# A change to a kernel

A Trainium2 kernel in raw Bass. Each change is traced through the code before it is run; then its result is given, and at the end why.

## The inputs

The reference program's inputs, by name, type and shape:

~~~text
L0_attn_hidden_states: float32 [4, 1024, 256]
L0_attn_cons_vec: float32 [16]
L0_attn_Wq: float32 [256, 256]
L0_attn_bq: float32 [256]
L0_attn_Wk: float32 [256, 256]
L0_attn_bk: float32 [256]
L0_attn_Wv: float32 [256, 256]
L0_attn_bv: float32 [256]
L0_attn_cg_W: float32 [256, 16]
L0_attn_cg_b: float32 [16]
L0_attn_am_W: float32 [16, 16]
L0_attn_am_b: float32 [16]
L0_attn_ca_Win: float32 [256, 768]
L0_attn_ca_bin: float32 [768]
L0_attn_ca_Wout: float32 [256, 256]
L0_attn_ca_bout: float32 [256]
L0_attn_mc_Win: float32 [256, 768]
L0_attn_mc_bin: float32 [768]
L0_attn_mc_Wout: float32 [256, 256]
L0_attn_mc_bout: float32 [256]
L0_attn_Wo: float32 [256, 256]
L0_attn_bo: float32 [256]
L0_ffn_router_w: float32 [256, 8]
L0_ffn_router_b: float32 [8]
L0_ffn_we_gate: float32 [8, 256, 256]
L0_ffn_we_up: float32 [8, 256, 256]
L0_ffn_we_down: float32 [8, 256, 256]
L1_attn_Wq: float32 [256, 256]
L1_attn_Wk: float32 [256, 256]
L1_attn_Wv: float32 [256, 256]
L1_attn_Wo: float32 [256, 256]
L1_attn_alpha_raw: float32 [1, 16, 1, 1]
L1_attn_beta_raw: float32 [1, 16, 1, 1]
L1_ffn_gate_w: float32 [16, 256]
L1_ffn_Wg: float32 [16, 1024, 256]
L1_ffn_Wu: float32 [16, 1024, 256]
L1_ffn_Wd: float32 [16, 256, 1024]
L1_ffn_Sg: float32 [512, 256]
L1_ffn_Su: float32 [512, 256]
L1_ffn_Sd: float32 [256, 512]
~~~

## The kernel

This version passes the check below. Parts that the changes do not touch are left out, as marked.

~~~python
import concourse.bass as bass
from concourse import mybir
from contextlib import ExitStack
F32 = mybir.dt.float32
BF16 = mybir.dt.bfloat16
I32 = mybir.dt.int32
ALU = mybir.AluOpType
ACT = mybir.ActivationFunctionType
AX = mybir.AxisListType
P = 128
B, T, D = 4, 1024, 256
N = B * T
KD = D // P
CH = 512
NCH = N // CH
TT = CH // P
H16, HD16 = 16, 16
# ... lines 18 to 29 left out
        self.sem, self.names, self.n, self.at = sem, list(names), len(names), 0
# ... lines 31 to 35 left out
    def wait(self, eng, i, name, back=0, alone=False):
        eng.wait_ge(self.sem, self.value(i, name, back))
        if alone:
            apart(eng, self.passed)
# ... lines 40 to 48 left out
class Count:
    def __init__(self, sem):
        self.sem, self.base = sem, 0
    def wait(self, eng, value):
        eng.wait_ge(self.sem, self.base + value)
    def up(self, ins, by=1):
        return ins.then_inc(self.sem, by)
    def start(self, eng, by):
        eng.sem_inc(self.sem, by)
class Moves:
    def __init__(self, sem, n=1, credit=1):
        self.sem, self.n, self.credit = sem, n, credit
    def start(self, eng):
        eng.sem_inc(self.sem, 16 * self.n)
    def wait(self, eng, i, back=0):
        eng.wait_ge(self.sem, (i + (1 + self.credit - back)) * (16 * self.n))
    def done(self, dma):
        return dma.then_inc(self.sem, 16)
class Order:
    def __init__(self, sem, names, passed):
        self.sem, self.passed, self.at = sem, passed, 0
# ... lines 70 to 75 left out
    def wait(self, eng, name, alone=False):
        eng.wait_ge(self.sem, self.value[name])
        if alone:
            apart(eng, self.passed)
class Stage:
# ... lines 81 to 83 left out
    def sb(self, name, shape, dt=F32):
        return self.ctx.enter_context(self.nc.sbuf_tensor(f"{self.name}_{name}", shape, dt))
    def ps(self, name, shape, dt=F32):
        return self.ctx.enter_context(self.nc.psum_tensor(f"{self.name}_{name}", shape, dt))
    def kept(self, name):
        return self.nc.alloc_semaphore(f"{self.name}_{name}")
    def sem(self, name):
        sem = self.lent["free"].pop(0) if self.lent["free"] else self.kept(name)
        self.sems.append(sem)
        return sem
    def steps(self, name, names):
        return Steps(self.sem(name), names, self.passed)
    def moves(self, name, n=1, credit=1, kept=False):
        return Moves((self.kept if kept else self.sem)(name), n, credit)
# ... lines 98 to 109 left out
def rows(w):
    return w.rearrange("(k p) n -> p k n", p=P)
def column(v):
    return v.rearrange("(k p) -> p k", p=P)
# ... lines 114 to 117 left out
def load_all(eng, pairs, sem):
    for dst, src in pairs:
        eng.dma_start(dst, src, allow_slow_non_contiguous=True).then_inc(sem, 16)
    return 16 * len(pairs)
def fill_identity(nc, pool, ident, made, before=0):
    nc.gpsimd.memset(ident, 0.0).then_inc(made, 1)
    pool.wait_ge(made, before + 1)
    nc.gpsimd.affine_select(out=ident, in_=ident, compare_op=ALU.not_equal, fill=1.0, base=0,
                            pattern=[[-1, P]], channel_multiplier=1).then_inc(made, 1)
# ... lines 127 to 142 left out
def project_hidden(nc, io, scr):
    with ExitStack() as ctx:
        st = Stage(nc, ctx, "proj", scr)
        T_KINDS = ("mod", "q", "k", "q2", "k2")
        PARTS = {"q": 3, "k": 3}
        WHOLE = ("q2", "k2")
        w = {x: st.sb("w_" + x, [P, KD, D]) for x in T_KINDS}
        wv = st.sb("wv", [P, KD, 2 * D])
# ... lines 151 to 161 left out
        v1, v2 = st.sb("v1", [P, TT, H16, 32]), st.sb("v2", [P, TT, D])
# ... lines 163 to 169 left out
        for job in jobs:
            dve_names += [("narrow", *job)] * (job[1] == "v") + [job] * (job[1] not in on_act)
            dve_names += split_names(job, PARTS[job[1]]) if job[1] in PARTS else []
        mm = st.steps("mm", jobs)
        act_s = st.steps("act", [x for x in jobs if x[1] in on_act])
# ... lines 175 to 182 stand in the diff
        block = st.block()
        ca, cab = io["L0_attn_ca_Win"], io["L0_attn_ca_bin"]
        weights = [[(am[:], io["am_W16"]), (cons[:], io["L0_attn_cons_vec"].rearrange("(p a) -> p a", a=1)),
                    (modbias["cgb"][:], io["cg_b16"].unsqueeze(0)), (modbias["amb"][:], io["am_b16"].unsqueeze(0)), (w["mod"][:], rows(io["cg_W16"]))],
                   [(w["q"][:], rows(io["L0_attn_Wq"])), (w["k"][:], rows(io["L0_attn_Wk"])),
                    (bias["q"][:], column(io["L0_attn_bq"])), (bias["k"][:], column(io["L0_attn_bk"]))],
                   [(w["q2"][:], rows(ca)[:, :, 0:D]), (w["k2"][:], rows(ca)[:, :, D:2 * D]),
                   (wv[:, :, 0:D], rows(io["L0_attn_Wv"])), (wv[:, :, D:2 * D], rows(ca)[:, :, 2 * D:3 * D]),
                   (bias["q2"][:], column(cab[0:D])), (bias["k2"][:], column(cab[D:2 * D])),
                   (bv[:, 0:D], io["L0_attn_bv"].partition_broadcast(P)),
# ... lines 193 to 198 stand in the diff
                load_all(sp, weights[n], s_w[n])
            for s in stored.values():
                s.start(sp)
            with sp.Fori(0, NCH // 2) as i:
                for j in range(2):
                    here = slice(j * CH, (j + 1) * CH)
                    for kind, n in PARTS.items():
# ... lines 206 to 209 left out
                    for kind in WHOLE:
                        act_s.wait(sp, i, (j, kind, KD - 1), alone=True)
                        stored[kind, j].done(sp.dma_start(rows(scr[kind][bass.ds(i * D, D), here]), whole[kind][j][:]))
                    dve_s.wait(sp, i, (j, *LAST))
# ... lines 214 to 221 stand in the diff
            have(pe, 0)
# ... lines 223 to 244 left out
        def _(act):
# ... lines 246 to 249 left out
            with act.Fori(0, NCH // 2) as i:
                for n, job in enumerate(jobs):
# ... lines 252 to 264 left out
                    else:
                        if (j, m) == (0, 0):
                            have(act, 1)
                        dve_s.wait(act, i, split_names((1 - j, kind, m), PARTS[kind])[-1], back=1 - j)
# ... lines 269 to 320 left out
def load_heads(eng, to, parts, numbers, g, sem):
    for e in range(2):
        rows_at = (0, 16, 32, 48, 64, 80) if e == 0 else (64, 80, 96, 112, 0, 16)
        for at, n in zip(rows_at, numbers):
            heads = parts[n, g * 64:(g + 1) * 64, :].rearrange("(jj e r) n -> e r jj n", e=2, r=HD16)[e]
            eng.dma_start(to[at:at + HD16, 2 * e:2 * e + 2, :], heads).then_inc(sem, 16)
def quad_attention(nc, scr, name, parts_q, parts_k, v, out, ahead):
    GROUPS, KT, HALF, Q = H16, T // P, 2, 4
    HALVES = GROUPS * HALF
# ... lines 330 to 334 left out
    with ExitStack() as ctx:
        st = Stage(nc, ctx, name, scr)
# ... lines 337 to 354 left out
        s_made, s_set = st.sem("made"), st.sem("set")
        s_const = [st.sem(f"const{s}") for s in range(SLOTS)]
        s_load = [st.sem(f"load{s}") for s in range(SLOTS)]
        s_ahead = st.sem("loaded_ahead")
        s_max, s_red, s_low, s_shift = st.sem("maxima_scored"), st.sem("reduced"), st.sem("lowest"), st.sem("shift_ready")
        s_turn, s_copied = st.sem("shift_turned"), st.sem("shift_copied")
        s_placed = [st.kept(f"shift_placed{s}") for s in range(2)]
# ... lines 362 to 368 stand in the diff
        turns = {g * KT + TURN_AT: g + 1 for g in range(HALVES - 1)}
# ... lines 370 to 375 left out
        bank_of = {x: n % RING for n, x in enumerate(users)}
# ... lines 377 to 382 stand in the diff
                s = g % SLOTS
# ... lines 384 to 388 left out
            def store(h):
                sp.wait_ge(s_res, h + 1)
                g = h // 2
                for j in range(Q):
                    sp.dma_start(out[g * 64 + j * HD16:g * 64 + (j + 1) * HD16, h % 2 * CH:(h % 2 + 1) * CH], res[h % 2][32 * j:32 * j + HD16, :])\
# ... lines 394 to 399 stand in the diff
                    sp.wait_ge(s_val, (g + 1) * HALF * KT)
                    load(g + SLOTS)
# ... lines 402 to 409 stand in the diff
            def ring_free(x):
# ... lines 411 to 441 left out
            def values(u):
                g, h, half, t = split(u)
                pe.wait_ge(s_exp, 2 * u + 2)
                if t == 0 and h:
                    pe.wait_ge(s_got, h)
# ... lines 447 to 470 left out
        def _(act):
# ... lines 472 to 476 left out
            def acc_out(h):
                act.wait_ge(s_val, (h + 1) * KT)
                if h >= 2:
                    act.wait_ge(s_res, h - 1)
                nc.scalar.activation(got[h % 2][:], acc[:], ACT.Copy).then_inc(s_got, 1)
# ... lines 482 to 495 left out
        def _(dve):
# ... lines 497 to 505 left out
            def make_shift(h):
# ... lines 507 to 509 left out
                to = shift[h % 2][:].rearrange("p t (e c) -> p t e c", e=2)[:, :, :, 32:36].rearrange("p t e (j c) -> p t e j c", c=2)
# ... lines 511 to 513 left out
                V.tensor_copy(to[:, :, :, :, 0], least[h % 2][:]).then_inc(s_low, 1)
                dve.wait_ge(s_low, 2 * h + 2)
                V.tensor_tensor(to[:, :, :, :, 1], least[h % 2][:], to[:, :, :, :, 0], ALU.subtract).then_inc(s_shift, 1)
# ... lines 517 to 535 left out
        def _(pool):
# ... lines 537 to 561 left out
            for h in range(HALVES):
                pool.wait_ge(s_got, h + 1)
# ... lines 564 to 571 left out
                if h:
                    pool.wait_ge(s_res, h)
                pool.dma_start(scr["turned"].rearrange("(x c) -> x c", c=16), rec[:]).then_inc(s_back, 16)
                pool.wait_ge(s_back, 16 * (h + 1))
                for j in range(Q):
                    pool.dma_start(inv[32 * j:32 * j + HD16, :], scr["turned"][j * CH:(j + 1) * CH].unsqueeze(0).broadcast_to([HD16, CH])).then_inc(s_inv, 16)
                pool.wait_ge(s_inv, 16 * Q * (h + 1))
                if h >= 2:
                    stored(pool, h - 2)
                G.tensor_tensor(res[h % 2][:], got[h % 2][:], inv[:], ALU.mult).then_inc(s_res, 1)
def pair_attention(nc, scr, name, q, k, v, out, ahead):
    PAIRS, KT, HALF = B * 2, T // P, 2
    HALVES = PAIRS * HALF
# ... lines 585 to 588 left out
    with ExitStack() as ctx:
        st = Stage(nc, ctx, name, scr)
# ... lines 591 to 613 left out
        s_made, s_set = st.sem("made"), st.sem("set")
        s_load = [st.sem(f"load{s}") for s in range(SLOTS)]
        s_ahead = st.sem("loaded_ahead")
        s_max, s_red, s_low, s_shift = st.sem("maxima_scored"), st.sem("reduced"), st.sem("lowest"), st.sem("shift_ready")
        s_turn, s_placed = st.sem("shift_turned"), st.sem("shift_placed")
# ... lines 619 to 625 stand in the diff
        unit = lambda u: (u // 16, u // KT, u // KT % HALF, u % KT)
        split_at = lambda p: 1 if p < 2 else KT * HALF * (p - 2) + 8
        def loaded(eng, p):
            if p:
                eng.wait_ge(s_load[p % SLOTS], (p // SLOTS + (p % SLOTS > 0)) * 16 * NL)
# ... lines 631 to 636 stand in the diff
                s, r = p % SLOTS, slice(p * P, (p + 1) * P)
# ... lines 638 to 641 left out
                sp.dma_start(vs[s][:], v[p // 2 * T:(p // 2 + 1) * T, p % 2 * P:(p % 2 + 1) * P].rearrange("(t p) c -> p t c", p=P)).then_inc(s_load[s], 16)
# ... lines 643 to 655 stand in the diff
            def maxima(m):
# ... lines 657 to 700 left out
            def values(u):
                p, g, h, t = unit(u)
                pe.wait_ge(s_exp, u + 1)
                if t == 0 and g:
                    pe.wait_ge(s_got, g)
# ... lines 706 to 708 left out
            def sum_keys(g):
                pe.wait_ge(s_add, (g + 1) * (KT - 1))
                pe.wait_ge(s_placed, min(g + 2, HALVES))
# ... lines 712 to 736 left out
        def _(act):
# ... lines 738 to 742 left out
            def sums_out(g):
                act.wait_ge(s_tot, g + 1)
                if g:
                    act.wait_ge(s_inv, g * PIECES)
                nc.scalar.activation(sums[:], aux[:], ACT.Copy).then_inc(s_sum, 1)
            def acc_out(g):
                act.wait_ge(s_val, (g + 1) * KT)
                if g:
                    act.wait_ge(s_res, g)
                nc.scalar.activation(got[:], acc[:], ACT.Copy).then_inc(s_got, 1)
# ... lines 753 to 782 left out
        def _(dve):
# ... lines 784 to 793 left out
            def make_shift(g):
# ... lines 795 to 797 left out
                to = shift[g % 2][:].rearrange("p t (a c) -> p t a c", a=2)
# ... lines 799 to 801 left out
                V.tensor_tensor(to[:, :, :, 1], least[g % 2][:], to[:, :, :, 0], ALU.subtract).then_inc(s_shift, 1)
            def invert(g, piece):
                if piece == 0:
                    dve.wait_ge(s_sum, g + 1)
                    if g:
                        dve.wait_ge(s_res, g)
                cols = slice(piece * P, (piece + 1) * P)
                V.reciprocal(inv[:, cols], sums[:, cols]).then_inc(s_inv, 1)
# ... lines 810 to 836 left out
        def _(pool):
            G = nc.gpsimd
            fill_identity(nc, pool, ident[:], s_made)
            def norm(g):
                pool.wait_ge(s_inv, (g + 1) * PIECES)
                pool.wait_ge(s_got, g + 1)
                if g >= 2:
                    pool.wait_ge(s_st[g % 2], 16 * (g // 2))
                G.tensor_tensor(res[g % 2][:], got[:], inv[:], ALU.mult).then_inc(s_res, 1)
# ... lines 846 to 858 left out
def mix_and_project(nc, io, scr):
    with ExitStack() as ctx:
        st = Stage(nc, ctx, "mix", scr)
        WHOLE = ("q", "k")
# ... lines 863 to 865 left out
        share = st.sb("share", [P, KD, CH])
        mixed = [st.sb(f"mixed{j}", [P, KD, CH]) for j in range(2)]
        whole = {x: [st.sb(f"{x}_whole{j}", [P, KD, CH]) for j in range(2)] for x in WHOLE}
# ... lines 869 to 879 left out
        emptied = lambda job: dve_s if job[1] == "v" else act_s
# ... lines 881 to 886 stand in the diff
        LAST = kinds[-1]
        @block.sync
# ... lines 889 to 894 stand in the diff
                    dve_s.wait(sp, i, (j, "mix", KD - 1), alone=True)
                    if loads:
                        loaded[j].done(sp.dma_start(causal[j][:], rows(scr["ctx2"][bass.ds((i + 1) * D, D), here])))
                        loaded[j].done(sp.dma_start(plain[j][:], rows(scr["ctx1"][bass.ds((i + 1) * D, D), here])))
                    stored["mix"].done(sp.dma_start(rows(scr["mixed"][bass.ds(i * D, D), here]), mixed[j][:]))
                    for kind in WHOLE:
                        act_s.wait(sp, i, (j, kind, KD - 1), alone=True)
                        stored[kind, j].done(sp.dma_start(rows(scr[kind + "3"][bass.ds(i * D, D), here]), whole[kind][j][:]))
                    dve_s.wait(sp, i, (j, *LAST), alone=True)
                    stored["v"].done(sp.dma_start(scr["v3"][bass.ds(i * T + j * CH, CH), :].rearrange("(t p) n -> p t n", p=P), v[:]))
            with sp.Fori(0, B - 1) as i:
# ... lines 906 to 912 left out
            sp.wait_ge(s_ahead, 16 * len(ahead))
# ... lines 914 to 978 left out
        + [(j, "normed", t) for t in range(tiles)]
# ... lines 980 to 996 left out
def meta_output(nc, io, scr):
    with ExitStack() as ctx:
        st = Stage(nc, ctx, "close", scr)
# ... lines 1000 to 1005 left out
        kept = lambda k, t, cols=slice(0, D): kept_rows(scr, k)[:, t // 2, t % 2, cols]
        share = st.sb("share", [P, KD, CH])
# ... lines 1008 to 1017 left out
        for k in CHUNKS:
# ... lines 1019 to 1021 left out
            dve_names += by_token("normed", k) + mixes(k + 1)
        mm_names += routers(NCH - 1)
        act_names += routers(NCH - 1)
# ... lines 1025 to 1030 stand in the diff
        s_x = [st.sem(f"loaded_x{j}") for j in range(2)]
        s_st = [st.sem(f"stored{j}") for j in range(2)]
        block = st.block()
        @block.sync
        def _(sp):
            def load(k):
                i, here, j = k // 2, slice(k % 2 * CH, (k % 2 + 1) * CH), k % 2
                mm.wait(sp, ("mix", k - 2, KD - 1))
                dve_s.wait(sp, ("mix", k - 2, KD - 1))
                sp.dma_start(meta[j][:], rows(scr["ctx3"][i * D:(i + 1) * D, here])).then_inc(s_in[j], 16)
# ... lines 1041 to 1046 stand in the diff
                dve_s.wait(sp, ("normed", k, TT - 1))
                for m in range(2):
                    sp.dma_start(scr["x1"][k * CH + m * D:k * CH + (m + 1) * D, :].rearrange("(t p) n -> p t n", p=P), kept_rows(scr, k)[:, m]).then_inc(s_st[k % 2], 16)
            for j in range(2):
                sp.wait_ge(s_st[j], 16 * NCH)
# ... lines 1052 to 1062 left out
        def _(pe):
# ... lines 1064 to 1082 left out
            for k in CHUNKS:
# ... lines 1084 to 1096 left out
                dve_s.wait(pe, ("normed", k, TT - 1))
# ... lines 1098 to 1159 left out
                    dve_s.done(V.tensor_scalar(kept(k, t), y[j][:, t, :], mv[j][:, t, 0:1], inv[j][:, t:t + 1], ALU.subtract, ALU.mult), ("normed", k, t))
# ... lines 1161 to 1169 left out
def routed_experts(nc, io, scr):
    E, W = NE8, 2 * D
    NONE = 3e38
    G8 = 16
    with ExitStack() as ctx:
        st = Stage(nc, ctx, "top2", scr)
# ... lines 1176 to 1198 left out
        g0, late, g1, free, to = slot("g0"), slot("late"), slot("g1"), slot("free"), slot("to")
# ... lines 1200 to 1211 left out
        s_w, s_made, c_ = st.sem("weights"), st.sem("made"), st.sem("chain")
# ... lines 1213 to 1219 left out
        MADE = 13
# ... lines 1221 to 1260 left out
        def _(pe):
            flat = lambda a: a[:].rearrange("p t e -> p (t e)")
            pe.wait_ge(s_made, MADE)
# ... lines 1264 to 1306 left out
            pe.wait_ge(s_w, 16 * 3 * E)
# ... lines 1308 to 1351 left out
        def _(dve):
            V, tt = nc.vector, nc.vector.tensor_tensor
            n = [0]
            def step(ins):
                n[0] += 1
                ins.then_inc(c_, 1)
# ... lines 1358 to 1364 stand in the diff
            step(tt(rank[:], eq[:], by_expert(first[:]), ALU.mult))
# ... lines 1366 to 1384 left out
            step(V.tensor_scalar(den[:], ex[:], 1.0, None, ALU.add))
# ... lines 1386 to 1391 stand in the diff
            step(V.tensor_copy(end[0][:], tiles[:]))
# ... lines 1393 to 1404 left out
            dve.wait_ge(s_made, MADE)
# ... lines 1406 to 1426 left out
            V.tensor_copy(to_i[:], to[:]).then_inc(s_idx, 1)
# ... lines 1428 to 1442 left out
def add_routed(nc, io, scr):
    BUFFERS = 4
    with ExitStack() as ctx:
        st = Stage(nc, ctx, "blend", scr)
# ... lines 1447 to 1461 left out
            act_names += [("root", k + 1)] * (k + 1 < NCH) + [("new", k)] + (turns(k - 1) if k else [])
# ... lines 1463 to 1469 stand in the diff
        @block.sync
        def _(sp):
            def load(k):
                if k >= BUFFERS:
                    dve_s.wait(sp, ("summed", k - BUFFERS, TT - 1))
                for to, from_ in ((ya, scr["y2"][0:N]), (yb, scr["y2"][N:2 * N])):
                    sp.dma_start(to[k % BUFFERS][:], tokens(from_, k)).then_inc(s_loaded[k % BUFFERS], 16)
            for k in range(BUFFERS):
                load(k)
# ... lines 1479 to 1488 stand in the diff
        @block.tensor
# ... lines 1490 to 1500 left out
        def _(act):
# ... lines 1502 to 1510 left out
            for k in CHUNKS:
# ... lines 1512 to 1514 left out
                if k >= 2:
                    act.wait_ge(s_st[k % 2], 16 * (k // 2))
# ... lines 1517 to 1525 left out
        def _(dve):
            V = nc.vector
            def sum_and_measure(k):
                j = k % BUFFERS
                dve.wait_ge(s_loaded[j], 32 * (k // BUFFERS + 1))
                if k >= BUFFERS:
                    act_s.wait(dve, ("new", k - BUFFERS))
                share = lambda c, t: shares[:, c, k * TT + t:k * TT + t + 1]
# ... lines 1534 to 1557 left out
HH = 2
HP = H16 // HH
C64 = 64
NC64 = T // C64
SUB = 16
# ... lines 1563 to 1566 left out
def memory_projections(nc, io, scr):
    G, QUADS, TILES = N // GROUP, GROUP // CH, GROUP // P
    PAIR = 2 * HD16
    HALVES = 2
    BUFFERS = 3
# ... lines 1572 to 1583 stand in the diff
        q = two("q", [P, KD, CH])
        square = two("square", [P, 2, D])
        length2, length, bounded, inv = (two(n, [P, TT * H16]) for n in ("length2", "length", "bounded", "inv"))
        laid = st.sb("laid", [P, HH, GROUP])
        masked = two("masked", [P, HH, 2, P])
        dots = st.sb("dots", [P, BUFFERS, PIECES, H16, SUB])
        v = dots[:, 0:2].rearrange("p b s h j -> p (b s h j)").rearrange("p (x n) -> p x n", n=D)
        A = two("A", [P, SUB, H16, SUB])
# ... lines 1592 to 1645 left out
        for g in range(G):
            for i in STEPS:
                dve_names += [(x, g, i, part) for x in ("share", "rows") for part in range(HALVES)]
# ... lines 1649 to 1662 stand in the diff
        products = lambda from_, half: from_[:, half * 2 * P:(half + 1) * 2 * P].rearrange("p (o s j) -> p o s j", o=2, j=SUB)
        def lay(eng, g, t, pieces):
            for s in pieces:
                n = t * PIECES + s
                eng.dma_start(A[g][n:n + 1, :, :, :], dots[s * SUB:(s + 1) * SUB, buffer(g, t), s]).then_inc(s_laid[buffer(g, t)], 16)
# ... lines 1668 to 1675 stand in the diff
                for t in range(TILES):
# ... lines 1677 to 1680 left out
            dve_s.wait(sp, ("rows", 0, 1, 1))
            sp.dma_start(by_piece(scr["s4"][0:GROUP, :]), k[0][:]).then_inc(s_s, 16)
            for g in range(G):
                for c in range(QUADS):
                    act_s.wait(sp, ("q", g, c, KD - 1))
                    sp.dma_start(rows(scr["q4T"])[:, :, g * GROUP + c * CH:g * GROUP + (c + 1) * CH], q[c % 2][:]).then_inc(s_q[c % 2], 16)
# ... lines 1687 to 1690 left out
            for half in range(HH):
                sp.dma_start(carried["kT"][:, half], keys_of_chunk(scr, half, 0)).then_inc(s_slot, 16)
            for b in range(B):
                sp.dma_start(carried["v"][32 * b:32 * b + SUB, :, b % 2, :], rows_of_chunk(scr, "v4", b, 0)).then_inc(s_slot, 16)
            for first, behind in LAST_ROWS:
                dve_s.wait(sp, ("rows", 1, first if first else 1, 1))
                sp.dma_start(by_piece(scr["s4"][GROUP:2 * GROUP, :])[:, first:behind], k[1][:, first:behind]).then_inc(s_s, 16)
            sp.wait_ge(s_slot, 16 * (HH + B))
# ... lines 1699 to 1702 left out
        def _(pool):
            fill_identity(nc, pool, ident[:], s_made)
            fill_blocks(nc, pool, blocks[:], s_made, 2)
            nc.gpsimd.memset(carried["v"][:], 0.0).then_inc(s_blank, 1)
            nc.gpsimd.memset(carried["s"][:], 0.0).then_inc(s_blank, 1)
            pool.wait_ge(s_beta, 1)
            nc.gpsimd.tensor_scalar(carried["beta_row"][:].rearrange("p (h d) -> p h d", d=HD16), beta[:].unsqueeze(2).broadcast_to([P, H16, HD16]),
                                    2.0, None, ALU.mult)
            pool.wait_ge(s_share, 4)
            for g in range(G):
                act_s.wait(pool, ("kT", g, QUADS - 1, HH - 1))
                for t in range(TILES):
# ... lines 1715 to 1717 left out
                    pool_s.done(nc.gpsimd.tensor_tensor(masked[t % 2][:], here, share_of[:].unsqueeze(3).broadcast_to([P, HH, 2, P]), ALU.mult),
# ... lines 1719 to 1725 stand in the diff
                if (kind, g, c) == ("v", 0, 0):
                    pe.wait_ge(s_wide, 16 * 2)
# ... lines 1728 to 1731 left out
                if kind in ("k", "v"):
                    w = wk if kind == "k" else wv
# ... lines 1734 to 1753 left out
                                                        laid[r, half, c * P:(c + 1) * P], start=True, stop=True)
# ... lines 1755 to 1761 stand in the diff
            def turned_keys(g, c):
                for m in range(HH):
                    mm.wait(act, ("kT", g, c, m))
                    if g == 1 and (c, m) == (0, 0):
                        act.wait_ge(s_kT, 16)
                    to = every_16th(laid[:, m, :])[:, c * TT:(c + 1) * TT, :]
                    act_s.done(copy(to, bank[banks_of(("kT", g, c, m))[0]][:].rearrange("p (x s) -> p x s", s=P)), ("kT", g, c, m))
# ... lines 1769 to 1797 left out
            for j in range(BUFFERS):
                act.wait_ge(s_laid[j], 16 * PIECES * len(range(j, G * TILES, BUFFERS)))
# ... lines 1800 to 1813 left out
        def _(dve):
# ... lines 1815 to 1817 left out
            V.tensor_reduce(parity[:], blocks[:].rearrange("p (a b) -> p b a", b=2), AX.X, ALU.add).then_inc(s_share, 1)
            dve.wait_ge(s_share, 2)
            V.tensor_scalar(raw[:], raw[:], -0.5, None, ALU.mult).then_inc(s_share, 1)
            dve.wait_ge(s_share, 3)
            tt(share_of[:], raw[:].unsqueeze(2).broadcast_to([P, HH, 2]), parity[:].unsqueeze(1).broadcast_to([P, HH, 2]), ALU.mult).then_inc(s_share, 1)
# ... lines 1823 to 1856 left out
            for g in range(G):
                for j in range(BUFFERS):
                    dve.wait_ge(s_laid[j], 16 * PIECES * len(range(j, (g + 1) * TILES, BUFFERS)))
                if g == 0:
                    act_s.wait(dve, ("kT", 0, QUADS - 1, HH - 1))
                for i in STEPS:
                    heads = lambda part: slice(part * HP * HD16, (part + 1) * HP * HD16)
                    laid_out = lambda part: own[part][:, 0:i * HP * HD16].rearrange("p (r h e) -> p r h e", r=i, h=HP)
                    for part in range(HALVES):
                        if i + 1 < SUB:
                            dve_s.wait(dve, ("rows", g, i + 1, part))
                        elif g > 0:
                            dve_s.wait(dve, ("rows", g - 1, 1, part))
# ... lines 1870 to 1872 left out
                    for part in range(HALVES):
                        dve_s.wait(dve, ("share", g, i, part))
# ... lines 1875 to 1880 left out
def fill_blocks(nc, pool, blocks, made, before):
    G = nc.gpsimd
    G.memset(blocks, 1.0).then_inc(made, 1)
    pool.wait_ge(made, before + 1)
    G.affine_select(out=blocks, in_=blocks, compare_op=ALU.is_ge, fill=0.0, base=0, pattern=[[-HD16, HP]], channel_multiplier=1).then_inc(made, 1)
    pool.wait_ge(made, before + 2)
    G.affine_select(out=blocks, in_=blocks, compare_op=ALU.is_ge, fill=0.0, base=HD16 - 1, pattern=[[HD16, HP]], channel_multiplier=-1).then_inc(made, 1)
def memory_steps(nc, io, scr):
    MEM_W = 0.1
    SPC = C64 // SUB
    W = 32
    SLOTS, AHEAD = 4, 2
    ROUNDS = NC64 // SLOTS
    with ExitStack() as ctx:
        st = Stage(nc, ctx, "steps", scr)
        two = lambda n, s: [st.sb(f"{n}{j}", s) for j in range(2)]
        carried = scr["carried"]
        many = lambda n, s: [carried[n]] + [st.sb(f"{n}{j}", s) for j in range(1, SLOTS)]
        kT = many("kT", [P, HH, B, C64])
        v, s_ = many("v", [P, SPC, 2, D]), many("s", [P, SPC, D])
        gates, beta_row = carried["gates"], carried["beta_row"]
# ... lines 1902 to 1911 left out
        s_made = st.sem("made")
        s_blank, s_blank_v, s_blank_s = (st.sem(n) for n in ("products_blank", "values_blank", "keys_blank"))
        steps = [(j, u) for j in range(SLOTS) for u in range(SPC)]
        before = lambda j, u: (steps[steps.index((j, u)) - 1], (j, u) == (0, 0))
# ... lines 1916 to 1927 left out
        stored = [st.moves(f"stored{j}") for j in range(2)]
        block = st.block()
        @block.sync
        def _(sp):
# ... lines 1932 to 1936 left out
            def load_rows(c, j, names=("v4", "s4")):
                for b in range(B):
                    to = {"v4": v[j][W * b:W * b + SUB, :, b % 2, :], "s4": s_[j][W * b:W * b + SUB]}
# ... lines 1940 to 2067 left out
    def __init__(self, sem, passed, credit=0):
        self.sem, self.passed, self.credit = sem, passed, credit
# ... lines 2070 to 2073 left out
    def wait(self, eng, t, alone=False):
        if isinstance(t, int) and t + self.credit < 0:
            return
        eng.wait_ge(self.sem, t + (1 + self.credit))
        if alone:
            apart(eng, self.passed)
def chunk_attention(nc, io, scr):
# ... lines 2081 to 2084 left out
    PAIRS = H16 // 2
    with ExitStack() as ctx:
        st = Stage(nc, ctx, "chunk", scr)
# ... lines 2088 to 2093 left out
        qT, kT = each("qT", [P, HH, P]), each("kT", [P, HH, P])
# ... lines 2095 to 2099 left out
        s2, probs, normed = (two(n, [P, H16, C64]) for n in ("s2", "probs", "pnorm"))
# ... lines 2101 to 2124 left out
        stored = st.moves("stored")
        s_w, s_made, s_zero = st.sem("weights"), st.sem("made"), st.sem("zero")
        block = st.block()
        def iterations(eng, body, last=NI + 2):
# ... lines 2129 to 2346 left out
    sb = lambda n, shape, dt=F32: ctx.enter_context(nc.sbuf_tensor(n, shape, dt))
# ... lines 2348 to 2350 left out
    for to, name in zip(scr["first"], ("x_WgT", "x_WuT", "x_WdT")):
        sp.dma_start(to[:], rows(io[name][0])).then_inc(sem, 16)
def shared_expert_and_choice(nc, io, scr):
# ... lines 2354 to 2363 left out
    GROUPS, WIDE = 4, P // 4
    HALVES = NCH // GROUPS
    with ExitStack() as ctx:
        st = Stage(nc, ctx, "choose", scr)
# ... lines 2368 to 2405 left out
        loaded, stored = st.moves("loaded_x"), st.moves("stored_y")
        s_up, s_wd, s_gate, s_router = st.sem("weights_up"), st.sem("weights_down"), st.sem("gate"), st.sem("router")
        s_pad, s_wide, s_laid = (st.sem(n) for n in ("gate_padding", "wide", "laid"))
        in_bank_before = lambda c, m, n: (c, m - 2) if m >= 2 else (c - 1, n - 2 + m)
        c_ = st.sem("chain")
        s_first, s_made, s_mm, s_ex = st.sem("first_expert"), st.sem("made"), st.sem("mm"), st.sem("ex")
# ... lines 2412 to 2457 left out
        def _(act):
            def evict(jobs):
                for c, kind, m in jobs:
# ... lines 2461 to 2464 left out
                    to = {"g": gel, "u": up, "d": down}[kind][m % 2]
# ... lines 2466 to 2635 left out
        st = Stage(nc, ctx, "expert", scr)
# ... lines 2637 to 2669 left out
        s_made = st.sem("made")
# ... lines 2671 to 2835 left out
        st = Stage(nc, ctx, "final", scr)
# ... lines 2837 to 2851 left out
        s_out = st.sem("stored")
# ... lines 2853 to 2899 left out
def hold(nc, ctx, scr, which):
# ... lines 2901 to 2907 stand in the diff
        scr["heads16"] = {"q": sb("heads16_q", [P, 4, T], BF16), "k": sb("heads16_k", [P, 4, T], BF16), "v": sb("heads16_v", [P, KT, 4, 32])}
# ... lines 2909 to 2918 left out
def first_chunks(scr, ctx, plain):
    to, halves = scr["chunks"], [slice(j * CH, (j + 1) * CH) for j in range(2)]
    return [(to[n][j][:], rows(src[0:D, halves[j]])) for j in range(2) for n, src in (("ctx", ctx), ("plain", plain))]
def first_heads(scr, q, k, v):
    to = scr["heads64"]
# ... lines 2924 to 2930 left out
def close_weights(io, scr):
    to = scr["close"]
# ... lines 2933 to 2936 left out
def build(nc, io):
# ... lines 2938 to 2940 left out
    scr = {n + "_part": d(n + "_part", (c, *by_head), BF16) for n, c in (("q", 3), ("k", 3))}
    scr |= {n: d(n, by_head) for n in ("q2", "k2", "q3", "k3", "ctx1", "ctx2", "ctx3", "mixed")}
    scr |= {"v1": d("v1", (N, H16 * 32))}
# ... lines 2944 to 2946 left out
    scr |= {n: d(n, by_feature) for n in ("kT",)}
    scr |= {"M": d("M", (NC64, B, P, HH * P))}
    scr |= {"turned": d("turned", (4 * CH,)), "sums": d("sums", (4 * CH,))}
    ctx = ExitStack()
    passed = ctx.enter_context(nc.semaphore("passed"))
    scr |= {"passed": passed, "lent": {"free": [], "resting": []}}
    scr["br"] = ctx.enter_context(nc.sbuf_tensor("router_bias", [P, NE8], F32))
    scr["logits"] = ctx.enter_context(nc.sbuf_tensor("router_logits", [P, NT32 + TT, NE8], F32))
# ... lines 2955 to 2960 stand in the diff
        with ExitStack() as first:
            hold(nc, first, scr, "heads16")
            project_hidden(nc, io, scr)
            quad_attention(nc, scr, "modulated", scr["q_part"], scr["k_part"], scr["v1"], scr["ctx1"], first_heads(scr, scr["q2"], scr["k2"], scr["v2"]))
        hold(nc, held, scr, "weights and chunks")
# ... lines 2966 to 2983 left out
def kernel(**inputs):
# ... lines 2985 to 2999 left out
    alpha, beta = a["L1_attn_alpha_raw"].reshape(H16), a["L1_attn_beta_raw"].reshape(H16)
    alpha, beta = a["L1_attn_alpha_raw"].reshape(H16), a["L1_attn_beta_raw"].reshape(H16)
# ... lines 3002 to 3006 left out
    io = {n: nc.dram_tensor(n, v.shape, mybir.dt.from_np(v.dtype), kind="ExternalInput").ap() for n, v in arrays.items()}
# ... lines 3008 to 3011 left out
~~~

## The check

Each version is built for the chip and then run in the instruction-level simulator with its race detector on. The run must end, and the outputs must be finite and agree with the reference within bounds. A version can fail by a data race, a semaphore race, a deadlock, NaN or inf, wrong values, a read of memory that it has not written, or a refusal by the build. The simulator fills memory that was never written with NaN and refuses most reads of bytes that still belong to an earlier tile.

## Change 1, to the kernel above

~~~diff
--- before.py
+++ after.py
@@ -175,8 +175,8 @@
         dve_s = st.steps("dve", dve_names)
         emptied = lambda job: act_s if job[1] in on_act else dve_s
         loaded = [st.moves(f"loaded{j}", credit=0, kept=True) for j in range(2)]
-        stored = {x: st.moves(f"stored_{x}", n) for x, n in {"q": KD, "k": KD, "v": 2}.items()}
-        stored |= {(x, j): st.moves(f"stored_{x}{j}") for x in WHOLE for j in range(2)}
+        stored = {x: st.moves(f"stored_{x}", n, kept=True) for x, n in {"q": KD, "k": KD, "v": 2}.items()}
+        stored |= {(x, j): st.moves(f"stored_{x}{j}", kept=True) for x in WHOLE for j in range(2)}
         s_w, s_modps, s_modb = [st.sem("weights_" + x) for x in ("mod", "q_k", "others")], st.sem("modps"), st.sem("modb")
         s_one = st.sem("one")
         s_heads = st.kept("first_heads")
@@ -193,6 +193,10 @@
                    (bv[:, D:2 * D], cab[2 * D:3 * D].partition_broadcast(P))]]
         have = lambda eng, n: eng.wait_ge(s_w[n], 16 * len(weights[n]))
         LAST = kinds[-1]
+        def all_stored(eng):
+            for x, s in stored.items():
+                s.wait(eng, NCH - 1 if x in (*PARTS, "v") else NCH // 2 - 1)
+        scr["stored_in_front"] = all_stored
         @block.sync
         def _(sp):
             for n in range(2):
@@ -214,8 +218,6 @@
                     chunk = bass.ds(i * T + j * CH, CH)
                     stored["v"].done(sp.dma_start(scr["v1"][chunk, :].rearrange("(t p) n -> p t n", p=P), v1[:].rearrange("p t h c -> p t (h c)")))
                     stored["v"].done(sp.dma_start(scr["v2"][chunk, :].rearrange("(t p) n -> p t n", p=P), v2[:]))
-            for x, s in stored.items():
-                s.wait(sp, NCH - 1 if x in (*PARTS, "v") else NCH // 2 - 1)
         @block.tensor
         def _(pe):
             mm.start(pe)
@@ -362,7 +364,8 @@
         s_sc, s_exp, s_val, s_got = st.sem("scored"), st.sem("exped"), st.sem("values_done"), st.sem("acc_out")
         s_gone, s_sums, s_rec, s_back, s_inv, s_res = (f(n) for f, n in (
             (st.kept, "sums_stored"), (st.kept, "sums_here"), (st.sem, "inverted"), (st.kept, "inverse_stored"), (st.kept, "inverse_here"), (st.sem, "normed")))
-        s_st = [st.sem(f"stored{s}") for s in range(2)]
+        s_st = [st.kept(f"stored{s}") for s in range(2)]
+        in_front = scr["stored_in_front"]
         block = st.block()
         NL = 25
         split = lambda u: (u // 16, u // KT, u // KT % HALF, u % KT)
@@ -377,6 +380,10 @@
         bank_before = {x: users[n - RING] for n, x in enumerate(users) if n >= RING}
         def stored(eng, h):
             eng.wait_ge(s_st[h % 2], 16 * Q * (h // 2 + 1))
+        def all_stored(eng):
+            for h in range(HALVES - 2, HALVES):
+                stored(eng, h)
+        scr["stored_in_front"] = all_stored
         @block.sync
         def _(sp):
             def load(g):
@@ -394,6 +401,7 @@
                         .then_inc(s_st[h % 2], 16)
             for g in range(1, SLOTS):
                 load(g)
+            in_front(sp)
             for g in range(GROUPS):
                 store(2 * g)
                 if g + SLOTS < GROUPS:
@@ -402,8 +410,6 @@
                 if g + SLOTS == GROUPS:
                     load_all(sp, ahead, s_ahead)
                 store(2 * g + 1)
-            for h in range(HALVES - 2, HALVES):
-                stored(sp, h)
             sp.wait_ge(s_ahead, 16 * len(ahead))
         @block.tensor
         def _(pe):
@@ -619,7 +625,8 @@
         s_high, s_rest = st.sem("high_parts"), st.sem("low_parts")
         s_sc, s_exp, s_val = st.sem("scored"), st.sem("exped"), st.sem("values_done")
         s_add, s_tot, s_sum = st.sem("probs_added"), st.sem("totalled"), st.sem("sums_out")
-        s_got, s_inv, s_res, s_st = st.sem("acc_out"), st.sem("inverted"), st.sem("normed"), [st.sem(f"stored{s}") for s in range(2)]
+        s_got, s_inv, s_res, s_st = st.sem("acc_out"), st.sem("inverted"), st.sem("normed"), [st.kept(f"stored{s}") for s in range(2)]
+        in_front = scr["stored_in_front"]
         block = st.block()
         NL = 3
         PIECES = 4
@@ -631,6 +638,10 @@
         def store(sp, g):
             sp.wait_ge(s_res, g + 1)
             sp.dma_start(out[g // 2 * P:(g // 2 + 1) * P, g % 2 * CH:(g % 2 + 1) * CH], res[g % 2][:]).then_inc(s_st[g % 2], 16)
+        def all_stored(eng):
+            for s in s_st:
+                eng.wait_ge(s, 16 * (HALVES // 2))
+        scr["stored_in_front"] = all_stored
         @block.sync
         def _(sp):
             for p in range(1, PAIRS):
@@ -643,13 +654,12 @@
                 if p >= SLOTS:
                     for g in (2 * (p - SLOTS), 2 * (p - SLOTS) + 1):
                         store(sp, g)
+            in_front(sp)
             for s in s_st:
                 sp.wait_ge(s, 16 * 2)
             load_all(sp, ahead, s_ahead)
             for g in range(2 * (PAIRS - SLOTS), HALVES):
                 store(sp, g)
-            for s in s_st:
-                sp.wait_ge(s, 16 * (HALVES // 2))
             sp.wait_ge(s_ahead, 16 * len(ahead))
         @block.tensor
         def _(pe):
@@ -881,6 +891,8 @@
         loaded = [st.moves(f"loaded{j}", 2) for j in range(2)]
         stored = {"v": st.moves("stored_v"), "mix": st.moves("stored_mix", 1)}
         stored |= {(x, j): st.moves(f"stored_{x}{j}") for x in WHOLE for j in range(2)}
+        in_front = scr["stored_in_front"]
+        scr["stored_in_front"] = lambda eng: None
         s_b, s_ahead = st.sem("bias"), st.sem("loaded_ahead")
         block = st.block()
         ahead = first_heads(scr, scr["q3"], scr["k3"], scr["v3"])
@@ -889,6 +901,7 @@
         def _(sp):
             for s in (*stored.values(), *loaded):
                 s.start(sp)
+            in_front(sp)
             def store_and_load(i, loads=True):
                 for j in range(2):
                     here = slice(j * CH, (j + 1) * CH)
@@ -1025,6 +1038,7 @@
         order = lambda n, names: Order(st.sem(n), names, scr["passed"])
         mm, act_s, dve_s = order("mm", mm_names), order("act", act_names), order("dve", dve_names)
         pool_s = order("pool", [("xb", k, t) for k in CHUNKS for t in range(TT)])
+        in_front = scr["stored_in_front"]
         s_made, s_b = (st.sem(n) for n in ("made", "bias_scaled"))
         s_in = [st.sem(f"loaded{j}") for j in range(2)]
         s_plain = [st.sem(f"loaded_plain{j}") for j in range(2)]
@@ -1041,6 +1055,7 @@
                 sp.dma_start(plain[j][:], rows(scr["mixed"][i * D:(i + 1) * D, here])).then_inc(s_plain[j], 16)
                 pool_s.wait(sp, ("xb", k - 2, TT - 1))
                 sp.dma_start(x[j][:], io["hidden"][k * CH:(k + 1) * CH, :].rearrange("(t p) n -> p t n", p=P)).then_inc(s_x[j], 16)
+            in_front(sp)
             for k in CHUNKS:
                 if k + 2 < NCH:
                     load(k + 2)
@@ -1358,7 +1373,7 @@
                 dve.wait_ge(c_, n[0])
             wide = lambda a: a.unsqueeze(2).broadcast_to([P, NT32, E])
             by_expert = lambda a: a.unsqueeze(1).broadcast_to([P, NT32, E])
-            dve.wait_ge(s_made, MADE - 3)
+            dve.wait_ge(s_made, 1)
             step(tt(logit[:], scr["logits"][:, TT:, :], by_expert(br[:]), ALU.add))
             step(V.tensor_reduce(m1[:], logit[:], AX.X, ALU.max))
             step(tt(eq[:], logit[:], wide(m1[:]), ALU.is_equal))
@@ -1386,6 +1401,7 @@
             step(V.reciprocal(shares[:, 0, :], den[:]))
             step(tt(shares[:, 1, :], ex[:], shares[:, 0, :], ALU.mult))
             dve.wait_ge(s_pre, 1)
+            dve.wait_ge(s_made, MADE - 3)
             step(V.tensor_copy(cnt[:], total))
             step(tt(reach[:], cnt[:].unsqueeze(2).broadcast_to([P, E, NT32]), steps_of[:].unsqueeze(1).broadcast_to([P, E, NT32]), ALU.is_gt))
             step(V.tensor_reduce(tiles[:], reach[:], AX.X, ALU.add))
@@ -1463,7 +1479,9 @@
         act_names += turns(NCH - 1)
         order = lambda n, names: Order(st.sem(n), names, scr["passed"])
         mm, dve_s, act_s = order("mm", [x_ for k in CHUNKS for x_ in turns(k)]), order("dve", dve_names), order("act", act_names)
-        s_made = st.sem("made")
+        s_made, s_ahead = st.sem("made"), st.sem("loaded_ahead")
+        to = scr["carried"]
+        ahead = [(scr["wk"][:], rows(io["m_WkT"])), (to["gates"][:], column(io["m_alpha16"])), (to["beta"][:], io["m_beta"].partition_broadcast(P))]
         s_loaded, s_st = [st.sem(f"loaded{j}") for j in range(BUFFERS)], [st.sem(f"stored{j}") for j in range(2)]
         block = st.block()
         tokens = lambda a, k: a[k * CH:(k + 1) * CH, :].rearrange("(t p) n -> p t n", p=P)
@@ -1479,10 +1497,13 @@
             for k in CHUNKS:
                 if k + BUFFERS < NCH:
                     load(k + BUFFERS)
+                if k + BUFFERS == NCH:
+                    load_all(sp, ahead, s_ahead)
                 act_s.wait(sp, ("new", k))
                 sp.dma_start(tokens(scr["x2"], k), new[k % 2][:]).then_inc(s_st[k % 2], 16)
             for j in range(2):
                 sp.wait_ge(s_st[j], 16 * (NCH // 2))
+            sp.wait_ge(s_ahead, 16 * len(ahead))
         @block.gpsimd
         def _(pool):
             fill_identity(nc, pool, ident[:], s_made)
@@ -1572,12 +1593,12 @@
     PIECES = P // SUB
     with ExitStack() as ctx:
         st = Stage(nc, ctx, "mproj", scr)
-        wk, wq, wv = (st.sb(x, [P, KD, D]) for x in ("wk", "wq", "wv"))
+        wk, wq, wv = scr["wk"], *(st.sb(x, [P, KD, D]) for x in ("wq", "wv"))
         ident = st.sb("ident", [P, P])
         blocks, parity = st.sb("blocks", [P, HP]), st.sb("parity", [P, 2])
         carried = scr["carried"]
         raw, share_of = carried["gates"], st.sb("share_of", [P, HH, 2])
-        beta = st.sb("beta", [P, H16])
+        beta = carried["beta"]
         two = lambda n, s: [st.sb(f"{n}{j}", s) for j in range(2)]
         xT = scr["xT"]
         k = two("k", [P, SUB, D])
@@ -1649,14 +1670,13 @@
         order = lambda n, names: Order(st.sem(n), names, scr["passed"])
         mm, act_s, dve_s = order("mm", jobs), order("act", act_names), order("dve", dve_names)
         pool_s = order("pool", [("masked", g, t) for g in range(G) for t in range(TILES)])
-        s_w, s_wide, s_made, s_share = (st.sem(n) for n in ("weights_k", "weights_v_q", "made", "share"))
+        s_wide, s_made, s_share = (st.sem(n) for n in ("weights_v_q", "made", "share"))
         s_beta, s_blank, s_slot = (st.sem(n) for n in ("beta", "slot_blank", "slot_loaded"))
         s_k, s_kT, s_v, s_s = (st.sem("stored_" + x) for x in ("k", "kT", "v", "s"))
         s_q = [st.sem(f"stored_q{j}") for j in range(2)]
         s_laid = [st.sem(f"dots_laid{j}") for j in range(BUFFERS)]
         block = st.block()
-        weights = [(wk[:], rows(io["m_WkT"])), (raw[:], column(io["m_alpha16"])),
-                   (beta[:], io["m_beta"].partition_broadcast(P)), (wv[:], rows(io["m_WvT"])), (wq[:], rows(io["m_WqT"]))]
+        weights = [(wv[:], rows(io["m_WvT"])), (wq[:], rows(io["m_WqT"]))]
         buffer = lambda g, t: (g * TILES + t) % BUFFERS
         emptied = lambda g, t: 16 * PIECES * ((g * TILES + t) // BUFFERS)
         by_piece_and_head = lambda g, t, p, half: dots[:, buffer(g, t), :, half * HP + 2 * p:half * HP + 2 * p + 2, :].rearrange("p s o j -> p o s j")
@@ -1668,8 +1688,7 @@
         by_piece = lambda a: a.rearrange("(s r) n -> s r n", r=SUB)
         @block.sync
         def _(sp):
-            load_all(sp, weights[0:3], s_w)
-            load_all(sp, weights[3:], s_wide)
+            load_all(sp, weights, s_wide)
             for g in range(G):
                 act_s.wait(sp, ("kT", g, QUADS - 1, HH - 1))
                 sp.dma_start(rows(scr["kT"])[:, :, g * GROUP:(g + 1) * GROUP], laid[:]).then_inc(s_kT, 16)
@@ -1719,7 +1738,6 @@
                                 ("masked", g, t))
         @block.tensor
         def _(pe):
-            pe.wait_ge(s_w, 16 * 3)
             pe.wait_ge(s_made, 2)
             for n, job in enumerate(jobs):
                 kind, g, c = job[0:3]
@@ -1755,7 +1773,6 @@
                 mm.done(last, job)
         @block.scalar
         def _(act):
-            act.wait_ge(s_w, 16 * 3)
             nc.scalar.activation(raw[:], raw[:], ACT.Sigmoid).then_inc(s_share, 1)
             nc.scalar.activation(beta[:], beta[:], ACT.Sigmoid).then_inc(s_beta, 1)
             copy = lambda out, src: nc.scalar.activation(out, src, ACT.Copy)
@@ -2901,7 +2918,7 @@
     KT = T // P
     sb = lambda name, shape, dt=F32: ctx.enter_context(nc.sbuf_tensor(name, shape, dt))
     if which == "steps":
-        scr["carried"] = {"gates": sb("carried_gates", [P, HH]), "beta_row": sb("carried_beta_row", [P, D]), "kT": sb("carried_kT", [P, HH, B, C64]),
+        scr["carried"] = {"beta": sb("carried_beta", [P, H16]), "gates": sb("carried_gates", [P, HH]), "beta_row": sb("carried_beta_row", [P, D]), "kT": sb("carried_kT", [P, HH, B, C64]),
                           "v": sb("carried_v", [P, C64 // SUB, 2, D]), "s": sb("carried_s", [P, C64 // SUB, D])}
         return
     if which == "heads16":
@@ -2955,6 +2972,7 @@
     steps_held, rows_held = ExitStack(), ExitStack()
     hold(nc, steps_held, scr, "steps")
     scr["xT"] = [rows_held.enter_context(nc.sbuf_tensor(f"x2_turned{g}", [P, KD, GROUP], F32)) for g in range(N // GROUP)]
+    scr["wk"] = rows_held.enter_context(nc.sbuf_tensor("memory_wk", [P, KD, D], F32))
     scr["shares"] = rows_held.enter_context(nc.sbuf_tensor("top_shares", [P, 2, NT32], F32))
     with ExitStack() as held:
         hold(nc, held, scr, "heads64")
~~~

### Trace

1. Hunks in order.
- project: the `stored` Moves become kept, and sync's closing waits move into `all_stored`, published as `scr["stored_in_front"]`.
- quad: `s_st` is kept, its end waits are published the same way, and `in_front(sp)` comes after the first loads.
- pair: `s_st` is kept, `in_front(sp)` follows the p loop, and the end waits are removed.
- mix: takes `in_front`, replaces the entry with a no-op and calls it at sync's start.
- meta_output: calls it before its k loop.
- routed_experts: the first DVE wait goes from `MADE - 3` (10) to 1, and 10 is awaited later.
- add_routed: three loads ahead under `s_ahead`.
- memory_projections: `wk` and `beta` come from held tensors, and `s_w` and its waits go.
- hold/build: `carried_beta` (64 bytes per partition) and `memory_wk` (2 KiB) are new.

2. Names. Can `in_front` be the wrong function? Project publishes before quad is built. Quad reads the entry before it overwrites it, and so does pair. Mix takes the first pair's function and leaves a no-op. A later attention stage takes the no-op and publishes its own, and meta takes that. The chain holds as far as printed.

3. Semaphores. Could a stage that no longer waits hand a live semaphore to its successor? `sem` pops from `lent["free"]`, while `kept` allocates a fresh one. Every semaphore whose wait now falls in a later stage is kept: stored_q, k, v, the four whole ones, quad's two and pair's two. Mix's own are not kept, and its entry is a no-op; its drain lines are left out but not in the diff. Counts: stored_q has n=2, so i=7 waits (7+2)*32 = 288, which is the start's 32 plus 8 chunks of 32. A whole buffer waits (3+2)*16 = 80 = 16 + 4*16. Quad h=30 and h=31 each wait 16*4*16 = 1024, which is 16 stores of four DMAs. Pair waits 16*8 = 128 on each. All reachable.

4. DRAM, quad. Before `in_front(sp)`, `for g in range(1, SLOTS): load(g)` reads `parts[n, g*64:...]`. For small SLOTS these groups belong to batch 0, stored in trip 0. Are those stores seen complete? Before the last trip's producers overwrite `whole`, `v1` and the parts, they have to respect earlier stores; the printed q/k/v emptying waits are partly left out. SP's last trip waits on those producers, which carries trip 0's completion to SP. The value of SLOTS is not printed. Groups from SLOTS on and `ahead` (q2, k2, v2) come after `in_front`. No fault visible here.

5. DRAM, pair and mix. Pair's loads of q2, k2, v2 follow quad's SP wait for project. Its `ahead` reads batch 0 of the contexts: ctx1 is covered by `in_front(sp)`, and ctx2 rows 0:256 are g 0..3, two per semaphore, so 16*2 matches. Mix waits before it loads row block i+1 of ctx2. Meta waits before load(2). DRAM reads are ordered.

6. SBUF, the other side of a store. The removed waits also said that DMAs had finished reading their source. Project's final trip issues the last `whole[kind][1]`, then `sp.dma_start(scr["v1"][chunk, :]..., v1[:]...)` and v2, and its block now ends with no wait on these. The sources were allocated by `st.sb` on an ExitStack, so they are released when the function returns. The DMA page says only the full completion increment shows the data landed; for these stores, issued from sync, neither the issue itself nor the engine barrier at the block's end shows it.

7. Does quad write those bytes before learning of completion? Quad's `Stage` allocates again from the released region: slot tensors, shift, got, res, inv and probabilities. Its first loads come ahead of `in_front(sp)`, as `for g in range(1, SLOTS): load(g)` shows. The wait, once reached, stands only on SP. Printed Pool, ACT and DVE code contains no such wait: `acc_out` waits on `s_val`, `make_shift` on quad's own semaphores. Their first writes depend on `s_heads` data and constants, not on project's last stores. Project's v1 is 4*16*32*4 = 8 KiB, v2 is 4 KiB and the four whole buffers 16 KiB, all after at least 14 KiB of weights. Quad's size and exact addresses are left out, so overlap is strongly suggested rather than added up.

8. The same question at quad to pair. Half 31's product ends with `s_res` 32; `store(31)` then issues four DMAs from `res[1]`, and SP awaits only `s_ahead`, which belongs to other DMAs. Pair calls `in_front(sp)` after loops over p=1..7 and up to twelve stores, very late. Any pair tensor over `res[1]` is written meanwhile without an edge. Pair to mix: SP does wait at the start, yet mix's PE, ACT and DVE are fed by chunks loaded ahead, so their first outputs need not follow SP. Meta is alike. Four transitions thus rely on addresses not meeting.

9. routed_experts. With `wait_ge(s_made, 1)`, DVE soon reads `first[:]` in `step(tt(rank[:], eq[:], by_expert(first[:]), ALU.mult))`. Is `first` complete at count 1? Its maker is left out. The later constants such as `steps_of` follow the wait for 10. Open, with no printed contradiction.

10. add_routed and memory_projections. At k=4, 4+4 == 8, so the three loads are issued once and `wait_ge(s_ahead, 48)` ends sync. They write `scr["wk"]`, carried gates and beta, all held since before. ACT's Sigmoid reads raw and beta in the next stage, after that wait and the block's end. `s_wide` now counts two loads and PE waits 32, equal. The star expression gives three tensors. Growth of about 2.1 KiB cannot be totalled.

11. Weighing. DRAM ordering and semaphore reuse are carefully covered. The weak place is SBUF reuse: stores still reading freed buffers while the next stage's engines and loads write, with no completion wait on those engines. The layout that could rescue it is unseen, as is the maker of `first`. A write-after-read race at a stage boundary, first at project to quad, is the likeliest failure.

Verdict before the run: it fails with a data race (chance of passing: 40 in 100).

### Result

The version read memory that it had not written, or went out of bounds.

~~~text
RuntimeError: Attempt to read data for sbuf tensor proj_v1 (id: 53) accessed memory that's potentially conflicting with
  - modulated_mx0 (line 85, 
~~~

## Why change 1 failed

Another version passed the same check. Against the failing version (the hunks that bear on the fault; 10 others are left out):

~~~diff
--- before.py
+++ after.py
@@ -175,8 +175,8 @@
         dve_s = st.steps("dve", dve_names)
         emptied = lambda job: act_s if job[1] in on_act else dve_s
         loaded = [st.moves(f"loaded{j}", credit=0, kept=True) for j in range(2)]
-        stored = {x: st.moves(f"stored_{x}", n, kept=True) for x, n in {"q": KD, "k": KD, "v": 2}.items()}
-        stored |= {(x, j): st.moves(f"stored_{x}{j}", kept=True) for x in WHOLE for j in range(2)}
+        stored = {x: st.moves(f"stored_{x}", n) for x, n in {"q": KD, "k": KD, "v": 2}.items()}
+        stored |= {(x, j): st.moves(f"stored_{x}{j}") for x in WHOLE for j in range(2)}
         s_w, s_modps, s_modb = [st.sem("weights_" + x) for x in ("mod", "q_k", "others")], st.sem("modps"), st.sem("modb")
         s_one = st.sem("one")
         s_heads = st.kept("first_heads")
@@ -193,10 +193,6 @@
                    (bv[:, D:2 * D], cab[2 * D:3 * D].partition_broadcast(P))]]
         have = lambda eng, n: eng.wait_ge(s_w[n], 16 * len(weights[n]))
         LAST = kinds[-1]
-        def all_stored(eng):
-            for x, s in stored.items():
-                s.wait(eng, NCH - 1 if x in (*PARTS, "v") else NCH // 2 - 1)
-        scr["stored_in_front"] = all_stored
         @block.sync
         def _(sp):
             for n in range(2):
@@ -218,6 +214,8 @@
                     chunk = bass.ds(i * T + j * CH, CH)
                     stored["v"].done(sp.dma_start(scr["v1"][chunk, :].rearrange("(t p) n -> p t n", p=P), v1[:].rearrange("p t h c -> p t (h c)")))
                     stored["v"].done(sp.dma_start(scr["v2"][chunk, :].rearrange("(t p) n -> p t n", p=P), v2[:]))
+            for x, s in stored.items():
+                s.wait(sp, NCH - 1 if x in (*PARTS, "v") else NCH // 2 - 1)
         @block.tensor
         def _(pe):
             mm.start(pe)
@@ -401,7 +394,6 @@
                         .then_inc(s_st[h % 2], 16)
             for g in range(1, SLOTS):
                 load(g)
-            in_front(sp)
             for g in range(GROUPS):
                 store(2 * g)
                 if g + SLOTS < GROUPS:
~~~

The message names a read of `proj_v1`. The only printed read of that tensor is sync's store `sp.dma_start(scr["v1"][chunk, :]..., v1[:]...)`, so the refused read is that DMA's, likely the last trip's. The change deletes project's closing loop `for x, s in stored.items(): s.wait(sp, ...)`. The project function's `ExitStack` frees `v1` when it returns, and project's block can now end with stores in flight.

Quad's `Stage` allocates from the freed space. The message shows that `modulated_mx0` conflicts with `proj_v1`. The moved wait `in_front(sp)` stands on sync alone, after `load(g)` for 1 to SLOTS-1. No printed wait makes the other engines' first writes, or those loads, follow the stores. Which instruction first used `mx0` is not printed.

The deciding rule comes from the DMA page: only the full completion increment shows that a DMA's data has landed. An issued store may still be reading its source. The checker's rule, from the message, is that such bytes may not be read through `proj_v1` once they belong to another tensor.

The repair puts the waits back before project's block ends, drops `all_stored` and removes `in_front(sp)` from quad. This cures the fault, since sync reaches the engine barrier at the block's end only once every store has completed, so no engine starts quad before that. A chip has the same missing order and would store wrong rows whenever `mx0` is written first; how often is not run.

The trace in hindsight. Steps 6 and 7 reached the cause, with `v1` named. Step 11 then called it a data race without weighing the check's own sentence that the simulator refuses most reads of bytes that still belong to an earlier tile. The hazard in step 6 is a pending read of a freed tensor whose space a new tensor takes, and the simulator reports that by the same kind of ownership check, as the message shows. Reading that sentence against `return self.ctx.enter_context(self.nc.sbuf_tensor(...))` and the `ExitStack` would have made a refused read at least as likely as a reported data race.

The chance of 40 was too high: no printed edge ordered the other engines' first writes, and only unseen addresses could rescue the version.

Step 7 sized the whole buffers from a shape printed only in mix; project's own allocation of them is left out. Its order, "all after" the 14 KiB of weights, does follow from the printed start of project. The recounted values 288, 80, 1024 and 128 hold.

The message does not concern the further boundaries in step 8, and the printed hunks do not show how the passing version ends quad and pair. Steps 9 and 10 concern other stages than the two that the message names, so they were not the reported fault.

To carry over. When a wait for outgoing stores is moved past the end of the scope that owns their source tensors, check every engine and load that may use the freed SBUF, as well as the readers of the stored DRAM. A wait on one queue in the next stage does not hold back the others.
